# A change to a kernel

A Trainium2 kernel in Tile for eight cores. Each change is traced through the code before it is run; then its result is given, and at the end why.

## The inputs

From the reference program:

~~~python
kernel_name = 'mk_seq_postln_d1_jaxref_r4_25c299'
_drawn_inputs = setup_float32
def setup_float32(seed: int=0):
    np.random.seed(seed)
    _w = jnp.asarray
    def _L0_attn_setup():
        import jax, jax.numpy as jnp
        import numpy as np
        EPS = 1.1920929e-07
        NUM_HEADS = 16
        SOFTCAP = 50.0
        def rms_norm(x):
            return x * jax.lax.rsqrt(jnp.mean(x * x, axis=-1, keepdims=True) + EPS)
        key = jax.random.key(0)
        ks = jax.random.split(key, 5)
        B, S, D = (2, 512, 256)
        x = jax.random.normal(ks[0], (B, S, D), dtype=jnp.float32)
        w_q = jax.random.normal(ks[1], (D, D), dtype=jnp.float32) * 0.02
        w_k = jax.random.normal(ks[2], (D, D), dtype=jnp.float32) * 0.02
        w_v = jax.random.normal(ks[3], (D, D), dtype=jnp.float32) * 0.02
        w_o = jax.random.normal(ks[4], (D, D), dtype=jnp.float32) * 0.02
        return {'x': x, 'w_q': w_q, 'w_k': w_k, 'w_v': w_v, 'w_o': w_o}
    _L0_attn_in = _L0_attn_setup()
    def _L0_ffn_setup():
        import jax, jax.numpy as jnp
        import numpy as np
        EMB = 256
        FF = 4 * EMB
        def _ternary(w):
            scale = jnp.maximum(jnp.mean(jnp.abs(w)), 1e-08)
            w_t = jnp.clip(jnp.round(w / scale), -1.0, 1.0)
            return w + jax.lax.stop_gradient(w_t - w)
        key = jax.random.key(0)
        kx, k1, k2, kb1, kb2 = jax.random.split(key, 5)
        x = jax.random.normal(kx, (4, 512, EMB), dtype=jnp.float32)
        lim1 = 1.0 / np.sqrt(EMB)
        lim2 = 1.0 / np.sqrt(FF)
        W1 = jax.random.uniform(k1, (FF, EMB), jnp.float32, -lim1, lim1)
        b1 = jax.random.uniform(kb1, (FF,), jnp.float32, -lim1, lim1)
        W2 = jax.random.uniform(k2, (EMB, FF), jnp.float32, -lim2, lim2)
        b2 = jax.random.uniform(kb2, (EMB,), jnp.float32, -lim2, lim2)
        return {'x': x, 'W1': W1, 'b1': b1, 'W2': W2, 'b2': b2}
    _L0_ffn_in = _L0_ffn_setup()
    _d = {'L0_attn_x': _L0_attn_in['x'], 'L0_attn_w_q': _L0_attn_in['w_q'], 'L0_attn_w_k': _L0_attn_in['w_k'], 'L0_attn_w_v': _L0_attn_in['w_v'], 'L0_attn_w_o': _L0_attn_in['w_o'], 'L0_ffn_W1': _L0_ffn_in['W1'], 'L0_ffn_b1': _L0_ffn_in['b1'], 'L0_ffn_W2': _L0_ffn_in['W2'], 'L0_ffn_b2': _L0_ffn_in['b2']}
    _x0 = _d['L0_attn_x']
    _d['L0_attn_x'] = jax.random.normal(jax.random.fold_in(jax.random.key(0), 1), (4, 1024, 256), dtype=_x0.dtype)
    del _x0
    return _d
def setup_float32(seed=0):
    import zlib
    import numpy as np
    out = dict(_drawn_inputs(seed))
    spreads = {}
    factors = {'L0_attn_w_q': 5.643,
     'L0_attn_w_k': 5.554,
     'L0_attn_w_v': 4.208,
     'L0_attn_w_o': 4.227,
     'L0_ffn_b1': 23.418,
     'L0_ffn_b2': 64.0}
    for name, (base, spread) in spreads.items():
        noise = np.random.default_rng([zlib.crc32(name.encode()), seed]).standard_normal(out[name].shape)
        drawn = base * np.exp(spread * noise) if base else spread * noise
        out[name] = jnp.asarray(drawn.astype(out[name].dtype))
    for name, factor in factors.items():
        out[name] = (out[name] * factor).astype(out[name].dtype)
    return out
def setup_inputs():
    return {k: jnp.asarray(v).astype(jnp.bfloat16) for k, v in setup_float32(0).items()}
~~~

## The kernel

This version passes the check below. Parts that the changes do not touch are left out, as marked.

~~~python
import math
import numpy as np
import ml_dtypes
import concourse.bass as bass
import concourse.tile as tile
from concourse import mybir
from concourse.libnrt import logical_to_physical_core_id, PhysicalAddress
from concourse.replica_groups import get_dma_mask_from_physical
BF = mybir.dt.bfloat16
F32 = mybir.dt.float32
F16 = mybir.dt.float16
ALU = mybir.AluOpType
ACT = mybir.ActivationFunctionType
AX = mybir.AxisListType
S = 1024
D = 256
NQ = 512
EPS_RMS = 1.1920929e-07
EPS_LN = 1e-5
CAP = 50.0
SHIFT = 4.0
LIMIT = 0.0
FF = 1024
ORDER = (0, 1, 2, 3)
def input_shard_spec():
    return {"L0_attn_x": (("core_a", "core_b"), None, None)}
def _consts():
    p = np.arange(128)
    b16 = (p[:, None] // 16 == p[None, :] // 16) / 16.0
    sel = np.zeros((4, 128, 128))
    for j in range(4):
        for i in range(16):
            for e in range(2):
                sel[e, 32 * j + i, 32 * j + 16 * e + i] = 1
                sel[2 + e, 32 * j + 16 + i, 32 * j + 16 * e + i] = 1
    i = np.arange(32)
    seen = [np.concatenate([2 * i[None, :] + r >= (p % 64)[:, None]] + 2 * [64 + 2 * i[None, :] + r >= p[:, None]], axis=1)
            for r in range(2)]
    par = np.zeros((128, 2))
    par[:, 0] = (p // 16) % 2 == 0
    par[:, 1] = (p // 16) % 2 == 1
    b = np.concatenate([b16, *seen, sel[0], sel[1], sel[2], sel[3]], axis=1)
    hide = np.concatenate([-4.0 * (np.arange(256)[None, :] > 2 * p[:, None] + r) for r in range(2)], axis=1)
    return b.astype(ml_dtypes.bfloat16), par.astype(np.float32), hide.astype(ml_dtypes.bfloat16)
def _plan(t):
    full = []
    for c in range(t):
        for j in range(4):
            bank = []
            for i in range(4):
                e, kb = divmod(4 * c + i, 2 * t)
                bank.append((e, kb, 128 * i, 0, 128, False))
            full.append((j, bank))
    diag = []
    for j in range(4):
        bank = [(e, 2 * t, 64 * e, 64, 64, False) for e in range(2)]
        for u in range(2):
            at, q = 128 + 96 * u, 64 * u
            for e in range(2):
                bank.append((e, 2 * t + u, at, q, 32, True))
            for e in range(2):
                bank.append((e, 2 * t + u, at + 32 + 32 * e, q + 32, 32, False))
        diag.append((j, bank))
    groups = [(512, full[i:i + 2]) for i in range(0, len(full), 2)]
    return groups + [(320, diag[0:2]), (320, diag[2:4])]
def kernel(tc, ins, outs):
# ... lines 67 to 70 left out
    par_r = pid % 2
# ... lines 72 to 76 left out
    with ExitStack() as ctx, tc.manual_schedule():
        cst = ctx.enter_context(tc.sbuf_pool(name="cst", bufs=1))
        big = ctx.enter_context(tc.sbuf_pool(name="big", bufs=1))
        wk = ctx.enter_context(tc.sbuf_pool(name="wk", bufs=2))
        ident_t = cst.tile([128, 128], BF, name="ident_t")
        warm = cst.tile([128, 512], BF, name="warm")
        eps_r = cst.tile([128, 1], F32, name="eps_r")
        shift = cst.tile([128, 1], F32, name="shift")
        mhalf = cst.tile([128, 1], F32, name="mhalf")
        junk = cst.tile([128, 1], F32, name="junk")
# ... lines 87 to 91 left out
        ident = ident_t[:]
        c_b = cst.tile([128, 832], BF, name="c_b")
        c_p = cst.tile([128, 2], F32, name="c_p")
        c_h = cst.tile([128, 256], BF, name="c_h")
        b16 = c_b[:, 0:128]
        xb = big.tile([128, 8, D], BF, name="xb")
        xv = x[0].rearrange("(k p) d -> p k d", p=128)
        wq = big.tile([128, 2, D], BF, name="wq")
        wkk = big.tile([128, 2, D], BF, name="wkk")
        wv = big.tile([128, 2, D], BF, name="wv")
        wo = big.tile([128, 2, D], BF, name="wo")
        w1tn = big.tile([128, 2, 2048], BF, name="w1tn")
        w1 = w1tn[:, 0, :].rearrange("p (t d) -> p t d", t=8)
        w2 = big.tile([128, 2, FF], BF, name="w2")
        xq = big.tile([128, 4, D], BF, name="xq")
# ... lines 107 to 119 left out
        b1 = cst.tile([128, FF], BF, name="b1")
        b1c = cst.tile([8, 128], BF, name="b1c")
        b1T = cst.tile([128, 8], F32, name="b1T")
        b2 = cst.tile([128, D], BF, name="b2")
        ones_f = cst.tile([128, 128], F32, name="ones_f")
        ones_r = cst.tile([128, 256], BF, name="ones_r")
        vaug = big.tile([128, 8, 16, 32], BF, name="vaug")
        vlow = big.tile([128, 8, 16, 32], BF, name="vlow")
# ... lines 128 to 137 left out
        recv = [big.tile([128, 8, D], BF, name=f"recv{t}") for t in range(4)]
        cc = ctx.enter_context(tc.collective(
            replica_groups=[list(range(8))], shared_outs=[r[:] for r in recv], sems=4))
        xT = big.tile([128, 2, S], BF, name="xT")
        wqT = big.tile([128, 2, D], BF, name="wqT")
        wkT = big.tile([128, 2, D], BF, name="wkT")
        wvT = big.tile([128, 2, D], BF, name="wvT")
        woT = big.tile([128, 2, D], BF, name="woT")
        kT = big.tile([128, 2, S], BF, name="kT")
        qf = big.tile([128, 2, NQ], BF, name="qf")
        qx = [big.tile([128, 2, NQ], BF, name=f"qx{e}") for e in range(2)]
        kz = big.tile([128, 2, 8, 128], BF, name="kz")
        msk = cst.tile([128, 96], BF, name="msk")
        low = cst.tile([128, 96], F16, name="low")
        with tc.psum_pool(name="pro", bufs=1) as pro, tc.sbuf_pool(name="prow", bufs=3) as prow:
            def bank(dt, cols, tag="bank", bufs=6):
                return pro.tile([128, cols], dt, name=tag, tag=tag, bufs=bufs)
            def transpose_w(w, wT, tag="bank", bufs=6):
                ps = bank(BF, 1024, tag, bufs)
                for t in range(2):
                    for kt in range(2):
                        nc.tensor.transpose(ps[:, kt * 256 + t * 128: kt * 256 + t * 128 + 128],
                                            w[:, t, kt * 128:(kt + 1) * 128], ident)
                nc.vector.tensor_copy(out=wT[:], in_=ps[:, 0:512].rearrange("p (k d) -> p k d", k=2))
            def transpose_x(half):
                for kt in range(2):
                    ps = bank(BF, 1024)
                    for bk in range(4):
                        nc.tensor.transpose(ps[:, bk * 128:(bk + 1) * 128], xb[:, half * 4 + bk, kt * 128:(kt + 1) * 128], ident)
                    nc.vector.tensor_copy(out=xT[:, kt, half * 512:(half + 1) * 512], in_=ps[:, 0:512])
            wps = bank(F32, 512)
            for _ in range(5):
                nc.tensor.matmul(wps[:], warm[:, 0:128], warm[:], start=True, stop=True)
            transpose_w(wkk, wkT)
            transpose_x(0)
            xTq = xT[:].rearrange("p k (i two) -> p k i two", two=2)
            def project(u):
                kind, T, half = u["kind"], u["T"], u["half"]
                ps = u["ps"] = bank(F32, 512, u["tag"], u["bufs"])
                for kt in range(2):
                    if kind == "k":
                        nc.tensor.matmul(ps[:], wkT[:, kt, T * 128:(T + 1) * 128], xT[:, kt, half * 512:(half + 1) * 512],
                                         start=kt == 0, stop=kt == 1)
                if kind == "q":
                    for Tq in range(2):
                        for kt in range(2):
                            rhs = xTq[:, kt, half * 256:(half + 1) * 256, bass.ds(par_r, 1)].rearrange("p i o -> p (i o)")
                            nc.tensor.matmul(ps[:, 256 * Tq:256 * Tq + 256], wqT[:, kt, Tq * 128:(Tq + 1) * 128], rhs,
                                             start=kt == 0, stop=kt == 1)
                u["sq"] = prow.tile([128, 512], BF, name="sq")
                nc.scalar.activation(out=u["sq"][:], in_=ps[:], func=ACT.Square)
            def norm(u):
                kind, T, half, ps = u["kind"], u["T"], u["half"], u["ps"]
                ms = bank(F32, 512, u["tag"], u["bufs"])
                nc.tensor.matmul(ms[:], b16, u["sq"][:], start=True, stop=True)
                rs = prow.tile([128, 512], F32, name="rs")
                nc.scalar.activation(out=rs[:], in_=ms[:], func=ACT.Abs_reciprocal_sqrt, bias=eps_r[:])
                if kind == "k":
                    dst = kT[:, T, half * 512:(half + 1) * 512]
                    nc.vector.tensor_tensor(out=dst, in0=ps[:], in1=rs[:], op=ALU.mult)
                    eng = nc.vector if (T, half) == (0, 0) else nc.gpsimd
                    low = dst.rearrange("p (k c) -> p k c", c=128)[:, :, 0:64]
                    for e in range(2):
                        eng.tensor_scalar(out=kz[:, T, 4 * half:4 * half + 4, 64 * e:64 * e + 64], in0=low,
                                          scalar1=c_p[:, e:e + 1], scalar2=None, op0=ALU.mult)
                else:
                    dst = qf[:, :, half * 256:(half + 1) * 256]
                    nc.vector.tensor_tensor(out=dst, in0=ps[:].rearrange("p (t i) -> p t i", t=2),
                                            in1=rs[:].rearrange("p (t i) -> p t i", t=2), op=ALU.mult)
                    for e in range(2):
                        nc.vector.tensor_scalar(out=qx[e][:, :, half * 256:(half + 1) * 256], in0=dst,
                                                scalar1=c_p[:, e:e + 1], scalar2=None, op0=ALU.mult)
            units = [dict(kind=k, T=T, half=h, tag="bank", bufs=6)
                     for h in range(2) for k, T in (("k", 0), ("k", 1), ("q", 0))]
            units[-1].update(tag="late", bufs=2)
            project(units[0])
            project(units[1])
            transpose_w(wq, wqT)
            transpose_x(1)
            norm(units[0])
            project(units[2])
            norm(units[1])
            project(units[3])
            norm(units[2])
            project(units[4])
            nc.vector.tensor_copy(
                out=msk[:].unsqueeze(1),
                in_=c_b[:, 128:320].rearrange("p (two i) -> p two i", two=2)[:, bass.ds(par_r, 1), :])
            norm(units[3])
            project(units[5])
            norm(units[4])
            transpose_w(wv, wvT)
            norm(units[5])
        psum = ctx.enter_context(tc.psum_pool(name="ps", bufs=1, reuse_waits="tile"))
        w1T = big.tile([128, 2, FF], BF, name="w1T")
        w2T = big.tile([128, 8, D], BF, name="w2T")
        def values(kb2):
            ps = psum.tile([128, 512], F32, name="v", tag="m", bufs=2)
            for u in range(2):
                kb = kb2 * 2 + u
                for kt in range(2):
                    nc.tensor.matmul(ps[:, u * 256:(u + 1) * 256], xT[:, kt, kb * 128:(kb + 1) * 128],
                                     wvT[:, kt, :], start=kt == 0, stop=kt == 1)
            nc.vector.tensor_copy(out=vaug[:, kb2 * 2:kb2 * 2 + 2, :, 0:16],
                                  in_=ps[:].rearrange("p (u h i) -> p u h i", u=2, h=16))
            for e in range(2):
                nc.gpsimd.tensor_copy(
                    out=vlow[64 * e:64 * e + 64, 2 * kb2:2 * kb2 + 2].rearrange("p k (h e) i -> p k h e i", e=2)[:, :, :, e, :],
                    in_=vaug[0:64, 2 * kb2:2 * kb2 + 2].rearrange("p k (h e) i -> p k h e i", e=2)[:, :, :, e, :])
        def wo_weights():
            ps = psum.tile([128, 1024], BF, name="m", tag="m", bufs=2)
            for t in range(2):
                for kt in range(2):
                    nc.tensor.transpose(ps[:, kt * 256 + t * 128: kt * 256 + t * 128 + 128],
                                        wo[:, t, kt * 128:(kt + 1) * 128], ident)
            nc.tensor.transpose(ps[:, 512:520], b1c[:], ident[0:8, 0:8])
            nc.vector.tensor_copy(out=woT[:], in_=ps[:, 0:512].rearrange("p (k d) -> p k d", k=2))
            nc.vector.tensor_copy(out=b1T[:], in_=ps[:, 512:520])
        def ternary(w, tn, nm):
            flat = w.rearrange("p a b -> p (a b)")
            sums = cst.tile([128, 4], F32, name=f"sum{nm}")
            tot = cst.tile([128, 1], F32, name=f"tot{nm}")
            thr = cst.tile([128, 3], F32, name=f"thr{nm}")
            def absolute(pc):
                nc.vector.tensor_reduce(out=sums[:, pc:pc + 1], in_=flat[:, pc * 512:(pc + 1) * 512], axis=AX.X, op=ALU.add,
                                        apply_absolute_value=True)
            def total():
                nc.vector.tensor_reduce(out=tot[:], in_=sums[:], axis=AX.X, op=ALU.add)
            def threshold():
                pt = psum.tile([128, 512], F32, name="m", tag="m", bufs=2)
                nc.tensor.matmul(pt[:, 0:1], ones_f[:], tot[:], start=True, stop=True)
                nc.vector.tensor_scalar(out=thr[:, 0:1], in0=pt[:, 0:1], scalar1=1.0 / (FF * D), scalar2=1e-8, op0=ALU.mult, op1=ALU.max)
                nc.vector.tensor_scalar(out=thr[:, 1:2], in0=thr[:, 0:1], scalar1=0.5, scalar2=None, op0=ALU.mult)
                nc.vector.tensor_scalar(out=thr[:, 2:3], in0=thr[:, 0:1], scalar1=-0.5, scalar2=None, op0=ALU.mult)
            def cut(pc):
                sl = slice(pc * 512, (pc + 1) * 512)
                neg = wk.tile([128, 512], BF, name="neg")
                nc.vector.tensor_scalar(out=neg[:], in0=flat[:, sl], scalar1=thr[:, 2:3], scalar2=None, op0=ALU.is_lt)
                nc.vector.scalar_tensor_tensor(out=tn[:, sl], in0=flat[:, sl], scalar=thr[:, 1:2], in1=neg[:],
                                               op0=ALU.is_gt, op1=ALU.subtract)
            return absolute, total, threshold, cut
        def w1_transpose(t1, kt):
            t1v = t1.rearrange("p (t d) -> p t d", t=8)
            ps = psum.tile([128, 1024], BF, name="m", tag="m", bufs=2)
            for ft in range(8):
                nc.tensor.transpose(ps[:, ft * 128:(ft + 1) * 128], t1v[:, ft, kt * 128:(kt + 1) * 128], ident)
            nc.vector.tensor_copy(out=w1T[:, kt, :], in_=ps[:])
        def w2_transpose(t2, f4):
            t2v = t2.rearrange("p (t f) -> p t f", t=2)
            ps = psum.tile([128, 1024], BF, name="m", tag="m", bufs=2)
            for u in range(4):
                for ot in range(2):
                    nc.tensor.transpose(ps[:, u * 256 + ot * 128:u * 256 + ot * 128 + 128],
                                        t2v[:, ot, (f4 * 4 + u) * 128:(f4 * 4 + u + 1) * 128], ident)
            nc.vector.tensor_copy(out=w2T[:, f4 * 4:(f4 + 1) * 4, :], in_=ps[:].rearrange("p (u d) -> p u d", u=4))
# ... lines 293 to 295 left out
        def make_tile(t):
# ... lines 297 to 303 left out
            c.yT = [big.tile([128, 2, 128], BF, name=f"yT{t}{T}") for T in range(2)]
            c.zT = wk.tile([128, 2, 128], BF, name="zT", bufs=4)
            c.h = wk.tile([128, 8, 128], F32, name="h", bufs=3) if t != ORDER[-1] else None
            c.hT = wk.tile([128, 8, 128], BF, name="hT", bufs=4)
# ... lines 308 to 312 left out
        def scores(g):
            sc = g.sc = psum.tile([128, 2, 512], F32, name="sc", tag="sc", bufs=2)
            for i in range(len(g.banks[0][1])):
                for b, (j, bank) in enumerate(g.banks):
                    e, kb, col, q0, w, shared = bank[i]
                    q0 += 128 * g.c.t
                    if shared and e:
                        continue
                    keys = kz[32 * j:32 * j + 32, g.T, kb, :] if shared else kT[32 * j:32 * j + 32, g.T, kb * 128:(kb + 1) * 128]
                    rhs = qf if shared else qx[e]
                    nc.tensor.matmul(sc[:, b, col:col + w], keys, rhs[32 * j:32 * j + 32, g.T, q0:q0 + w], start=True, stop=True)
        def tanh(g, st):
            if st.th is None:
                st.th = wk.tile([128, 3072], F16, name="th", bufs=3)
            n = g.cols * len(g.banks)
            g.at = st.size
            st.size += n
            nc.scalar.activation(out=st.th[:, g.at:g.at + n].rearrange("p (b w) -> p b w", w=g.cols),
                                 in_=g.sc[:, 0:len(g.banks), 0:g.cols], func=ACT.Tanh, scale=1.0 / (4.0 * CAP))
            if st is steps[-1]:
                v = st.th[:, g.at:g.at + n].rearrange("p (b w) -> p b w", w=g.cols)
                v = v[:, :, 128:320].rearrange("p b (u w) -> p b u w", u=2)
                nc.vector.tensor_tensor(out=v, in0=v, op=ALU.add,
                                        in1=low[:].unsqueeze(1).unsqueeze(1).to_broadcast([128, len(g.banks), 2, 96]))
        def exps(st):
            st.pt = wk.tile([128, 3072], BF, name="pt", bufs=3)
            nc.scalar.activation(out=st.pt[:, 0:st.size], in_=st.th[:, 0:st.size], func=ACT.Exp, scale=CAP, bias=shift[:])
            for g in st.groups:
                g.p = st.pt[:, g.at:g.at + g.cols * len(g.banks)].rearrange("p (b w) -> p b w", w=g.cols)
                if g.cols == 320 and st is not steps[-1]:
                    v = g.p[:, :, 128:320].rearrange("p b (u w) -> p b u w", u=2)
                    nc.vector.tensor_tensor(out=v, in0=v, op=ALU.mult,
                                            in1=msk[:].unsqueeze(1).unsqueeze(1).to_broadcast([128, len(g.banks), 2, 96]))
        def pairs(groups):
            out = []
            for g in groups:
                if out and len(out[-1]) == 1 and out[-1][0].T == g.T and out[-1][0].c is g.c and out[-1][0].cols == g.cols \
                        and not {j for j, _ in out[-1][0].banks} & {j for j, _ in g.banks}:
                    out[-1].append(g)
                else:
                    out.append([g])
            return out
        def pv(groups):
            for pair in pairs(groups):
                c, T = pair[0].c, pair[0].T
                if c.acc[T] is None:
                    c.acc[T] = psum.tile([128, 2, 256], F32, name="acc", tag="acc", bufs=2)
                acc = c.acc[T]
                for i in range(len(pair[0].banks[0][1])):
                    for g, b, j, bank in [(g, b, j, bank) for g in pair for b, (j, bank) in enumerate(g.banks)]:
                        e, kb, col, q0, w, shared = bank[i]
                        h = 8 * T + 2 * j + e
                        c.left[T] -= 1
                        first = (T, j) not in c.seen
                        c.seen.add((T, j))
                        val = vlow if shared else vaug
                        nc.tensor.matmul(acc[32 * j:32 * j + 32, e, q0:q0 + w], val[:, kb, h, :],
                                         g.p[:, b, col:col + w], start=first, stop=c.left[T] < 4,
                                         skip_group_check=True)
                if c.left[T] == 0:
                    ev = c.evs[T] = wk.tile([128, 2, 128], BF, name="ev", bufs=3)
                    nc.vector.tensor_copy(out=ev[:], in_=acc[:, :, 0:128])
                    if c.t != ORDER[-1] or T == 0:
                        push(on_pe, 2, normalize, c, T)
        def normalize(c, T):
            ev = c.evs[T]
            yl = psum.tile([128, 2, 128], F32, name="m", tag="m", bufs=2)
            for k in (1, 0):
                for e in range(2):
                    nc.tensor.matmul(yl[:, k, :], selv[:, 2 * k + e, :], ev[:, e, :], start=e == 0, stop=e == 1)
            rl = wk.tile([128, 128], F32, name="rl")
            nc.vector.reciprocal(out=rl[:], in_=yl[:, 1, :])
            nc.vector.tensor_tensor(out=c.yT[T][:, 0, :], in0=yl[:, 0, :], in1=rl[:], op=ALU.mult)
            if T == 1:
                push(on_pe, 2, attn_out, c)
        unsafe = []
        drm = ctx.enter_context(tc.tile_pool(name="drm", bufs=1, space=bass.MemoryType.DRAM))
        flag = cst.tile([1, 1], mybir.dt.int32, name="flag")
        DECIDERS = [mybir.EngineType.PE, mybir.EngineType.Pool]
        def check():
            sq = big.tile([128, 2, S], mybir.dt.int16, name="sq")
            for i, src in enumerate((kT[:, 0, :], kT[:, 1, :], qf[:].rearrange("p a b -> p (a b)"))):
                nc.gpsimd.tensor_tensor(out=sq[:, min(i, 1), :].bitcast(BF), in0=src, in1=src, op=ALU.mult)
                if i:
                    nc.gpsimd.tensor_tensor(out=sq[:, 0, :], in0=sq[:, 0, :], in1=sq[:, 1, :], op=ALU.max)
            n = S // 2
            while n:
                nc.gpsimd.tensor_tensor(out=sq[:, 0, 0:n], in0=sq[:, 0, 0:n], in1=sq[:, 0, n:2 * n], op=ALU.max)
                n //= 2
            most = cst.tile([1, 1], F32, name="most")
            nc.gpsimd.tensor_reduce(out=most[:], in_=sq[:, 0, 0:1].bitcast(BF), axis=AX.C, op=ALU.max)
            nc.gpsimd.tensor_scalar(out=flag[:], in0=most[:], scalar1=LIMIT, scalar2=None, op0=ALU.is_gt)
            push(on_pe, 14, decide)
        def decide():
            unsafe.append(nc.values_load(flag[0:1, 0:1], engines=DECIDERS, min_val=0, max_val=1))
            for arm in tc.Switch({mybir.EngineType.Pool: unsafe[0]}, 2):
                if arm:
                    exact()
        def exact():
            pool = nc.gpsimd
            qd = drm.tile([D, NQ], BF, name="qd")
            kd = drm.tile([D, S], BF, name="kd")
            vd = drm.tile([16, S, 16], BF, name="vd")
            yd = drm.tile([128, D], BF, name="yd")
            num = big.tile([128, 2], F32, name="num")
            kv = xb[:].rearrange("p a b -> p (a b)")
            prod = w1tn[:].rearrange("p a b -> p (a b)").bitcast(F32)
            qb = big.tile([128, 16], BF, name="qb")
            u = big.tile([128, S], F32, name="ue")
            w = big.tile([128, 256], F32, name="we")
            y = big.tile([128, 16], F32, name="y16")
            ye = big.tile([128, D], BF, name="ye")
            yt = big.tile([128, 128], BF, name="yt")
            pool.memset(num[:, 0:1], math.e)
            pool.memset(num[:, 1:2], -1.0)
            pool.dma_start(out=qd[:].rearrange("(T p) i -> p T i", p=128), in_=qf[:])
            pool.dma_start(out=kd[:].rearrange("(T p) i -> p T i", p=128), in_=kT[:])
            for kb in range(8):
                pool.dma_start(out=vd[:, kb * 128:(kb + 1) * 128, :].rearrange("h p d -> p h d"), in_=vaug[:, kb, :, 0:16])
            def fold(buf, n, op):
                while n > 1:
                    n //= 2
                    op(buf[:, 0:n], buf[:, n:2 * n])
            def add(a, b):
                pool.tensor_tensor(out=a, in0=a, in1=b, op=ALU.add)
            def larger(a, b):
                pool.tensor_tensor(out=a, in0=a, in1=b, op=ALU.subtract)
                pool.tensor_scalar(out=a, in0=a, scalar1=0.0, scalar2=None, op0=ALU.max)
                add(a, b)
            def power(buf):
                pool.tensor_tensor(out=buf, in0=num[:, 0:1].to_broadcast([128, 128]), in1=buf, op=ALU.pow)
            for c in tiles:
                for h in range(16):
                    pool.dma_start(out=qb[:], in_=qd[16 * h:16 * h + 16, 128 * c.t:128 * c.t + 128].rearrange("d i -> i d"))
                    blocks = [u[:, 128 * b:128 * b + 128] for b in range(2 * c.t + 2)]
                    for b, ub in enumerate(blocks):
                        kb = kv.rearrange("p (d k) -> p d k", d=16)
                        pd = prod.rearrange("p (d k) -> p d k", d=16)
                        pool.dma_start(out=kb, in_=kd[16 * h:16 * h + 16, 128 * b:128 * b + 128].unsqueeze(0).to_broadcast([128, 16, 128]))
                        pool.tensor_tensor(out=pd, in0=kb, in1=qb[:].unsqueeze(2).to_broadcast([128, 16, 128]), op=ALU.mult)
                        fold(pd, 16, add)
                        pool.tensor_scalar(out=ub, in0=pd[:, 0], scalar1=2.0 / (4.0 * CAP), scalar2=None, op0=ALU.mult)
                        power(ub)
                        pool.tensor_scalar(out=ub, in0=ub, scalar1=1.0, scalar2=None, op0=ALU.add)
                        pool.tensor_tensor(out=ub, in0=ub, in1=num[:, 1:2].to_broadcast([128, 128]), op=ALU.pow)
                        pool.tensor_scalar(out=ub, in0=ub, scalar1=-2.0, scalar2=1.0, op0=ALU.mult, op1=ALU.add)
                    pool.tensor_tensor(out=u[:, 256 * c.t:256 * c.t + 256], in0=u[:, 256 * c.t:256 * c.t + 256], in1=c_h[:], op=ALU.add)
                    top, den = w[:, 0:128], w[:, 128:256]
                    pool.tensor_copy(out=top, in_=blocks[0])
# ... lines 462 to 488 left out
        def moments(src):
            st = wk.tile([128, 6], F32, name="st", bufs=4)
            nc.vector.bn_stats(out=st[:], in_=src)
            return st
        def spread(st):
            mv = wk.tile([128, 2], F32, name="mv", bufs=4)
            ve = wk.tile([128, 1], F32, name="ve", bufs=4)
            rstd = wk.tile([128, 1], F32, name="rstd", bufs=4)
            nc.vector.bn_aggr(out=mv[:], in_=st[:])
            nc.vector.tensor_scalar(out=ve[:], in0=mv[:, 1:2], scalar1=EPS_LN, scalar2=None, op0=ALU.add)
            nc.gpsimd.tensor_tensor(out=rstd[:], in0=ve[:], in1=mhalf[:], op=ALU.pow)
            return mv, rstd
        def project_out(c, halves):
            if 0 in halves:
                c.wops = psum.tile([128, 512], F32, name="m", tag="m", bufs=2)
            for J in halves:
                nc.tensor.matmul(c.wops[:, 0:256], c.yT[J][:, bass.ds(unsafe[0], 1), :].rearrange("p o q -> p (o q)"), woT[:, J, :],
                                 start=J == 0, stop=J == 1)
        def attn_out(c):
            project_out(c, (0, 1) if c is not cz else (1,))
            wops = c.wops
            c.r = wk.tile([128, 256], F32, name="r", bufs=3)
            nc.vector.tensor_tensor(out=c.r[:], in0=wops[:, 0:256], in1=xq[:, c.t, :], op=ALU.add)
            c.st = moments(c.r[:])
            if c is not cz:
                c.st = spread(c.st)
                push(on_dve, 1, normed_rows, c)
        def normed_rows(c):
            mv, rstd = c.st
            c.zb = wk.tile([128, 256], BF, name="zb", bufs=3)
            nc.vector.tensor_scalar(out=c.zb[:], in0=c.r[:], scalar1=mv[:, 0:1], scalar2=rstd[:], op0=ALU.subtract, op1=ALU.mult)
            c.z = wk.tile([128, 256], F32, name="z", bufs=4)
            if c is not cz:
                nc.gpsimd.tensor_scalar(out=c.z[:], in0=c.r[:], scalar1=mv[:, 0:1], scalar2=rstd[:], op0=ALU.subtract, op1=ALU.mult)
            push(on_pe, 1, turned_rows, c)
        def turned_rows(c):
            tp = psum.tile([128, 1024], BF, name="m", tag="m", bufs=2)
            for kt in range(2):
                nc.tensor.transpose(tp[:, kt * 128:(kt + 1) * 128], c.zb[:, kt * 128:(kt + 1) * 128], ident)
            nc.vector.tensor_copy(out=c.zT[:], in_=tp[:, 0:256].rearrange("p (k q) -> p k q", k=2))
            if c is not cz:
                nc.gpsimd.tensor_tensor(out=c.z[:], in0=c.z[:], in1=b2[:], op=ALU.add)
                push(on_pe, 1, hidden, c, 0)
                push(on_pe, 2, hidden, c, 4)
        def bias(hp, f):
            for u in range(2):
                nc.tensor.matmul(hp[:, u, :], b1[:, (f + u) * 128:(f + u + 1) * 128], ones_r[:, 0:128], start=u == 0, stop=False,
                                 skip_group_check=True)
        def up(hp, c, f, biased=False):
            for u in range(2 if biased else 4):
                for kt in range(2):
                    nc.tensor.matmul(hp[:, u, :], w1T[:, kt, (f + u) * 128:(f + u + 1) * 128], c.zT[:, kt, :],
                                     start=kt == 0 and not biased, stop=kt == 1, skip_group_check=biased)
        def hidden(c, f):
            hp = psum.tile([128, 4, 128], F32, name="m", tag="m", bufs=2)
            up(hp, c, f)
            nc.vector.tensor_tensor(out=c.h[:, f:f + 4, :], in0=hp[:], in1=b1T[:, f:f + 4].unsqueeze(2).to_broadcast([128, 4, 128]),
                                    op=ALU.add)
        def down(fp, c, f, biased=False):
            for ft in range(f, f + 4):
                nc.tensor.matmul(fp, c.hT[:, ft, :], w2T[:, ft, :], start=ft == 0 and not biased, stop=ft == 7)
        def residual(fp, c):
            c.r2 = wk.tile([128, 256], F32, name="r2", bufs=4)
            nc.vector.tensor_tensor(out=c.r2[:], in0=fp, in1=c.z[:], op=ALU.add)
        def result(c):
            mv, rstd = c.scale
            c.ob = big.tile([128, D], BF, name=f"ob{c.t}")
            nc.vector.tensor_scalar(out=c.ob[:], in0=c.r2[:], scalar1=mv[:, 0:1], scalar2=rstd[:], op0=ALU.subtract, op1=ALU.mult)
        def ship(cs):
            for arm in tc.SwitchCoreId([mybir.EngineType.Pool, mybir.EngineType.SP], n=256):
                rank = arm.logical % 8
                root = logical_to_physical_core_id(arm.logical - rank, arm.node_id_4, trn_type="TRN2")
                pa = PhysicalAddress.from_phys(root, node_id=arm.node_id_4)
                mask = get_dma_mask_from_physical(int(arm) % 128, root)
                use = [e for e in range(16) if mask >> e & 1][:8]
                for c in cs if rank else ():
                    cc.remote_dma(recv[c.t][:, rank, :], c.ob[:], remote_sem=cc.sems[c.t], pid=pa.pnc,
                                  routing_id=pa.rid, dma_engine_mask=sum(1 << e for e in use))
                if rank == 0:
                    if ca in cs:
                        cc.wait_entry_barrier(synchronizes=[r[:] for r in recv])
                    for c in cs:
                        nc.gpsimd.tensor_copy(out=recv[c.t][:, 0, :], in_=c.ob[:])
                        cc.wait_inc(cc.sems[c.t], 56, acquire=[recv[c.t][:]])
                        ov = out[:, 256 * c.t:256 * (c.t + 1), :].rearrange("b (p two) d -> p b (two d)", two=2)
                        rv = recv[c.t][:].rearrange("p (b two) d -> p b (two d)", two=2)
                        nc.sync.dma_start(out=ov, in_=rv)
        slots = [0]
        on_pe, on_dve = [], []
        def push(queue, delay, f, *a):
            queue.append((slots[0] + delay, f, a))
        def slot():
            slots[0] += 1
            for queue in (on_dve, on_pe):
                for i, (ready, f, a) in enumerate(queue):
                    if ready <= slots[0] and (f is not hidden or weights_done) and (f is not attn_out or unsafe) \
                            and (f is not decide or weights_done):
                        del queue[i]
                        f(*a)
                        break
        weights_done = []
        def weight_chain(w, tn, nm, transposes, then):
            absolute, total, threshold, cut = ternary(w, tn, nm)
            def sums(pc):
                absolute(pc)
                if pc < 3:
                    push(on_dve, 1, sums, pc + 1)
                else:
                    total()
                    push(on_pe, 1, limit)
            def limit():
                threshold()
                push(on_dve, 1, cuts, 0)
            def cuts(pc):
                cut(pc)
                if pc < 3:
                    push(on_dve, 1, cuts, pc + 1)
                else:
                    push(on_pe, 1, turn, 0)
            def turn(k):
                transposes(tn, k)
                if k == 0:
                    push(on_pe, 1, turn, 1)
                else:
                    then()
            push(on_dve, 1, sums, 0)
        for kb2 in range(1, 4):
            push(on_pe, 4 * kb2 - 3, values, kb2)
        push(on_pe, 2, check)
        push(on_pe, 2, wo_weights)
        tn2 = big.tile([128, 2048], BF, name="tn2")
        weight_chain(w1, w1tn[:, 1, :], "1", w1_transpose, lambda: (
            weights_done.append(1), weight_chain(w2[:], tn2[:], "2", w2_transpose, lambda: None)))
        tiles = [make_tile(t) for t in ORDER]
        groups = []
        for c in tiles:
            for T in range(2):
                for cols, banks in c.plan:
                    g = Group()
                    g.c, g.T, g.cols, g.banks = c, T, cols, banks
                    groups.append(g)
        steps = []
        for i, g in enumerate(groups):
            n = g.cols * len(g.banks)
            if i in (0, 2, len(groups) - 2) or steps[-1].cols + n > 3072:
                st = Step()
                st.groups, st.cols, st.size, st.th = [], 0, 0, None
                steps.append(st)
            steps[-1].groups.append(g)
            steps[-1].cols += n
        nc.gpsimd.tensor_scalar(out=low[:], in0=msk[:], scalar1=4.0, scalar2=-4.0, op0=ALU.mult, op1=ALU.add)
        todo = list(groups[2:])
        def advance(st, before):
            n = len(st.groups)
            before = pairs(before)
            for i, g in enumerate(st.groups):
                tanh(g, st)
                if todo:
                    scores(todo.pop(0))
                for pair in before[i * len(before) // n:(i + 1) * len(before) // n]:
                    pv(pair)
                slot()
        scores(groups[0])
        scores(groups[1])
        values(0)
        for g in steps[0].groups:
            tanh(g, steps[0])
            scores(todo.pop(0))
        ca, cb, cd, cz = tiles
        for k, st in enumerate(steps):
            before = steps[k - 1].groups if k else []
            if k + 1 < len(steps):
                advance(steps[k + 1], before)
            else:
                while on_pe or on_dve:
                    slot()
                hp = [psum.tile([128, 2, 128], F32, name=f"hp{f}", tag=tag, bufs=2) for f, tag in ((0, "sc"), (1, "acc"))]
                fpa = psum.tile([128, 256], F32, name="fpa", tag="sc", bufs=2)
                for f in range(2):
                    bias(hp[f][:], 2 * f)
                wps = psum.tile([128, 512], F32, name="wps", tag="m", bufs=2)
                for _ in range(4):
                    nc.tensor.matmul(wps[:], warm[:, 0:128], warm[:], start=True, stop=True)
                pv(before)
            exps(st)
# ... lines 674 to 678 left out
        hp.append(psum.tile([128, 4, 128], F32, name="hp2", tag="acc", bufs=2))
        for _ in range(2):
            nc.tensor.matmul(hp[2][:].rearrange("p a b -> p (a b)"), warm[:, 0:128], warm[:], start=True, stop=True)
        bias(hp[2][:], 4)
        down(fpa[:], ca, 0)
# ... lines 684 to 688 left out
        fpb = psum.tile([128, 256], F32, name="fpb", tag="m", bufs=2)
        down(fpb[:], cb, 0)
        down(fpb[:], cb, 4)
        fpd = psum.tile([128, 256], F32, name="fpd", tag="sc", bufs=2)
# ... lines 693 to 695 left out
        off = wk.tile([128, 1], F32, name="off")
# ... lines 697 to 711 left out
        fpz = psum.tile([128, 256], F32, name="fpz", tag="m", bufs=2)
        nc.tensor.matmul(fpz[:], ident, b2[:], start=True, stop=False)
        hp.append(psum.tile([128, 2, 128], F32, name="hp3", tag="m", bufs=2))
# ... lines 715 to 726 left out
~~~

## The check

Each version is built for the chip and then run in the instruction-level simulator with its race detector on. The run must end, and the outputs must be finite and agree with the reference within bounds. A version can fail by a data race, a semaphore race, a deadlock, NaN or inf, wrong values, a read of memory that it has not written, or a refusal by the build. The simulator fills memory that was never written with NaN and refuses most reads of bytes that still belong to an earlier tile. Tile gives a tile its slot at its first write; tiles of one tag take their slots in the order in which the code first writes them, while other ready work may be reordered; a deadlock over slots is found when the kernel is built.

## Change 1, to the kernel above

~~~diff
--- before.py
+++ after.py
@@ -19,7 +19,7 @@
 EPS_LN = 1e-5
 CAP = 50.0
 SHIFT = 4.0
-LIMIT = 0.0
+LIMIT = 18.0
 FF = 1024
 ORDER = (0, 1, 2, 3)
 def input_shard_spec():
@@ -195,10 +195,9 @@
                 if kind == "k":
                     dst = kT[:, T, half * 512:(half + 1) * 512]
                     nc.vector.tensor_tensor(out=dst, in0=ps[:], in1=rs[:], op=ALU.mult)
-                    eng = nc.vector if (T, half) == (0, 0) else nc.gpsimd
                     low = dst.rearrange("p (k c) -> p k c", c=128)[:, :, 0:64]
                     for e in range(2):
-                        eng.tensor_scalar(out=kz[:, T, 4 * half:4 * half + 4, 64 * e:64 * e + 64], in0=low,
+                        nc.vector.tensor_scalar(out=kz[:, T, 4 * half:4 * half + 4, 64 * e:64 * e + 64], in0=low,
                                           scalar1=c_p[:, e:e + 1], scalar2=None, op0=ALU.mult)
                 else:
                     dst = qf[:, :, half * 256:(half + 1) * 256]
@@ -207,28 +206,75 @@
                     for e in range(2):
                         nc.vector.tensor_scalar(out=qx[e][:, :, half * 256:(half + 1) * 256], in0=dst,
                                                 scalar1=c_p[:, e:e + 1], scalar2=None, op0=ALU.mult)
-            units = [dict(kind=k, T=T, half=h, tag="bank", bufs=6)
-                     for h in range(2) for k, T in (("k", 0), ("k", 1), ("q", 0))]
-            units[-1].update(tag="late", bufs=2)
+            units = [dict(kind=k, T=T, half=0, tag="bank", bufs=6) for k, T in (("k", 0), ("k", 1), ("q", 0))]
             project(units[0])
             project(units[1])
             transpose_w(wq, wqT)
-            transpose_x(1)
             norm(units[0])
             project(units[2])
             norm(units[1])
-            project(units[3])
             norm(units[2])
-            project(units[4])
             nc.vector.tensor_copy(
                 out=msk[:].unsqueeze(1),
                 in_=c_b[:, 128:320].rearrange("p (two i) -> p two i", two=2)[:, bass.ds(par_r, 1), :])
-            norm(units[3])
-            project(units[5])
-            norm(units[4])
-            transpose_w(wv, wvT)
-            norm(units[5])
         psum = ctx.enter_context(tc.psum_pool(name="ps", bufs=1, reuse_waits="tile"))
+        def turn_wv():
+            ps = psum.tile([128, 1024], BF, name="m", tag="m", bufs=2)
+            for t in range(2):
+                for kt in range(2):
+                    nc.tensor.transpose(ps[:, kt * 256 + t * 128: kt * 256 + t * 128 + 128],
+                                        wv[:, t, kt * 128:(kt + 1) * 128], ident)
+            nc.vector.tensor_copy(out=wvT[:], in_=ps[:, 0:512].rearrange("p (k d) -> p k d", k=2))
+        def turn_x():
+            ps = psum.tile([128, 1024], BF, name="m", tag="m", bufs=2)
+            for kt in range(2):
+                for bk in range(4):
+                    nc.tensor.transpose(ps[:, kt * 512 + bk * 128:kt * 512 + bk * 128 + 128],
+                                        xb[:, 4 + bk, kt * 128:(kt + 1) * 128], ident)
+            nc.vector.tensor_copy(out=xT[:, :, 512:1024], in_=ps[:].rearrange("p (k c) -> p k c", k=2))
+        spare = big.tile([128, S], F32, name="spare")
+        def late_project(u):
+            ps = psum.tile([128, 512], F32, name="m", tag="m", bufs=2)
+            if u["kind"] == "k":
+                for kt in range(2):
+                    nc.tensor.matmul(ps[:], wkT[:, kt, u["T"] * 128:u["T"] * 128 + 128], xT[:, kt, 512:1024],
+                                     start=kt == 0, stop=kt == 1)
+            else:
+                for T in range(2):
+                    for kt in range(2):
+                        rhs = xTq[:, kt, 256:512, bass.ds(par_r, 1)].rearrange("p i o -> p (i o)")
+                        nc.tensor.matmul(ps[:, 256 * T:256 * T + 256], wqT[:, kt, T * 128:T * 128 + 128], rhs,
+                                         start=kt == 0, stop=kt == 1)
+            raw = u["raw"] = wk.tile([128, 512], F32, name="raw", bufs=2) if u["T"] == 0 else spare[:, 0:512]
+            nc.vector.tensor_copy(out=raw[:], in_=ps[:])
+            sq = u["sq"] = wk.tile([128, 512], BF, name="neg")
+            nc.gpsimd.tensor_tensor(out=sq[:], in0=raw[:], in1=raw[:], op=ALU.mult)
+            push(on_pe, 2, late_square, u)
+        def late_square(u):
+            ms = psum.tile([128, 512], F32, name="m", tag="m", bufs=2)
+            nc.tensor.matmul(ms[:], b16, u["sq"][:], start=True, stop=True)
+            rs = u["rs"] = wk.tile([128, 512], F32, name="lrs", bufs=1)
+            nc.vector.tensor_scalar(out=rs[:], in0=ms[:], scalar1=EPS_RMS, scalar2=None, op0=ALU.add)
+            nc.gpsimd.tensor_tensor(out=rs[:], in0=rs[:], in1=mhalf[:].to_broadcast([128, 512]), op=ALU.pow)
+            push(on_dve, 2, late_norm, u)
+        def late_norm(u):
+            T, raw, rs = u["T"], u["raw"], u["rs"]
+            if u["kind"] == "k":
+                dst = kT[:, T, 512:1024]
+                nc.vector.tensor_tensor(out=dst, in0=raw[:], in1=rs[:], op=ALU.mult)
+                low = dst.rearrange("p (k c) -> p k c", c=128)[:, :, 0:64]
+                for e in range(2):
+                    nc.vector.tensor_scalar(out=kz[:, T, 4:8, 64 * e:64 * e + 64], in0=low,
+                                            scalar1=c_p[:, e:e + 1], scalar2=None, op0=ALU.mult)
+                if T == 1:
+                    push(on_pe, 1, check)
+            else:
+                dst = qf[:, :, 256:512]
+                nc.vector.tensor_tensor(out=dst, in0=raw[:].rearrange("p (t i) -> p t i", t=2),
+                                        in1=rs[:].rearrange("p (t i) -> p t i", t=2), op=ALU.mult)
+                for e in range(2):
+                    nc.vector.tensor_scalar(out=qx[e][:, :, 256:512], in0=dst,
+                                            scalar1=c_p[:, e:e + 1], scalar2=None, op0=ALU.mult)
         w1T = big.tile([128, 2, FF], BF, name="w1T")
         w2T = big.tile([128, 8, D], BF, name="w2T")
         def values(kb2):
@@ -418,7 +464,7 @@
             kv = xb[:].rearrange("p a b -> p (a b)")
             prod = w1tn[:].rearrange("p a b -> p (a b)").bitcast(F32)
             qb = big.tile([128, 16], BF, name="qb")
-            u = big.tile([128, S], F32, name="ue")
+            u = spare
             w = big.tile([128, 256], F32, name="we")
             y = big.tile([128, 16], F32, name="y16")
             ye = big.tile([128, D], BF, name="ye")
@@ -614,8 +660,9 @@
             push(on_dve, 1, sums, 0)
         for kb2 in range(1, 4):
             push(on_pe, 4 * kb2 - 3, values, kb2)
-        push(on_pe, 2, check)
-        push(on_pe, 2, wo_weights)
+        for i, (kind, T) in enumerate((("q", 0), ("k", 0), ("k", 1))):
+            push(on_pe, 2 + i, late_project, dict(kind=kind, T=T))
+        push(on_pe, 5, wo_weights)
         tn2 = big.tile([128, 2048], BF, name="tn2")
         weight_chain(w1, w1tn[:, 1, :], "1", w1_transpose, lambda: (
             weights_done.append(1), weight_chain(w2[:], tn2[:], "2", w2_transpose, lambda: None)))
@@ -650,6 +697,8 @@
                 slot()
         scores(groups[0])
         scores(groups[1])
+        turn_wv()
+        turn_x()
         values(0)
         for g in steps[0].groups:
             tanh(g, steps[0])
~~~

### Trace

1. The diff, in order.
 - `LIMIT` goes from 0.0 to 18.0.
 - `norm`: the `kz` masks of half 0 all go to `nc.vector`.
 - `units` keeps half 0 only; the half-1 projections, `transpose_x(1)` and `transpose_w(wv, wvT)` leave the prologue.
 - New: `turn_wv`, `turn_x`, `spare` (4 KiB), `late_project`, `late_square`, `late_norm`. They use PSUM tag "m" (2), and wk tags "raw" (2), "neg" (2) and "lrs" (1).
 - `exact`: `u = spare`, replacing the "ue" tile.
 - Queue: three `late_project` entries at delays 2, 3, 4; `wo_weights` at 5; `check` is pushed from `late_norm`.
 - `turn_wv()` and `turn_x()` come before `values(0)`.

2. `LIMIT` feeds only `is_gt` in `check`, so it decides whether `flag` is 0 or 1. With 0.0 any nonzero square takes the `exact` arm. With 18.0 the ordinary arm can be taken. The lines that make the second `yT` plane are left out, so nothing more can be said of `exact`. The tanh path is used in the main work either way.

3. The masks on VectorE: `kz` for half 0 is `tensor_scalar` from SBUF into SBUF, with a `[128,1]` scalar from `c_p`. Legal, and written before any `scores` in the code.

4. `turn_wv` writes 512 BF columns of a 2 KiB "m" tile. `turn_x` writes kt*512 + bk*128, so 0 to 1023, exactly one bank. The copy fills `xT[:, :, 512:1024]`. `wvT` is written ahead of `values(0)`, and `xT` half 1 ahead of `values(2)` and `late_project`. Neither is read early.

5. Engine legality of the late chain. `raw` is copied out of PSUM by VectorE; GpSimd squares the SBUF copy into BF. `late_square` reads PSUM on VectorE and runs `pow` on GpSimd over SBUF, with `mhalf` broadcast, as `spread` already does at one column. The Trainium skill, on PSUM, bars GpSimd from PSUM; none of these operands lies there. `spare[:, 0:512]` accepts `raw[:]` as an access pattern. `spare` holds k1's raw values until `late_norm`; `check`, and so `decide`, is pushed after that, so the `exact` reuse comes later.

6. The queue by hand. At the start `on_pe` is values1 (1), values2 (5), values3 (9), q (2), k0 (3), k1 (4), wo (5). A call of `slot()` increments, then takes the first ready entry of each list.
 - Slot 1: values1.
 - Slot 2: `late_project` q, pushing `late_square` q ready at 4, at the tail behind wo.
 - Slot 3: k0, its square ready at 5.
 - Slot 4: k1, its square ready at 6.
 - Slot 5: values2 comes first in the list.
 - Slot 6: values3 is not ready; wo precedes the square of q.
 - Slot 7: `late_square` q, pushing `late_norm` q on `on_dve`, ready at 9.
 - Slot 8: `late_square` k0, its norm ready at 10.
 - Slot 9: `late_norm` q, the first writer of `qf` and `qx` columns 256:512; values3 on the other list.
 - Slot 10: `late_norm` k0 and `limit`. Slot 11: square of k1. Slot 13: `late_norm` k1.

7. Can the small tags take this? "neg" has two slots and three `sq` tiles: k1's square at slot 4 must wait for the matmul of q at slot 7. GpSimd work written after it includes the `vlow` copies of values2, but `pv` between slots 4 and 7 reads tile 0 only, key blocks 0 and 1, whose copies are earlier. That wait does not close a cycle. "lrs" has one slot: k0's VectorE write at slot 8 needs q's tile released, and its last reader is `late_norm` q at slot 9, later on VectorE. If the written order were kept strictly, that would be a cycle. Ready work may be reordered, and `late_norm` q can go ahead of the blocked write; what `tc.manual_schedule()` does here is not shown. This stays a possible deadlock, not a certain one.

8. When are the half-1 queries first read? With `_plan(t)` per tile (the `c.plan` assignment is in left-out lines of `make_tile`, but `_plan` has this one evident use), t=0 gives 2 groups per T, 4 in all: 0 to 3. t=1 gives 4 full entries, so 2 + 2 groups per T: 4 to 11. Tile 2 therefore starts at group 12, with a full group. Its query offset is `q0 += 128 * g.c.t`, which is 256. `scores` then reads `qx[e][32*j:32*j+32, 0, 256:384]`.

9. In which trip is group 12 scored? `scores(groups[0])` and `scores(groups[1])` run first. `steps[0]` has groups 0 and 1, because `i == 2` starts a new step, so its loop pops groups 2 and 3. Each trip of `advance` then does `tanh`, pops one group, does `pv`, and calls `slot()` last. Trip 1 pops group 4 and ends with slot 1; trip 5 pops 8; trip 9 pops 12 and only then calls slot 9.

10. So the code issues the matmuls of group 12, reading `qx[0]` columns 256:384, before the call that writes them. Is there another writer? `norm` of q now runs for half 0 only and fills `half * 256:(half + 1) * 256`, that is 0:256. The removed `units` entry with `half=1` was the writer. No printed line presets `qx`, which is allocated after the left-out setup lines. Dependencies follow written order, so the later write is ordered behind the read, not ahead of it. Reordering cannot put it right: the matmul has no dependence on that write.

11. The key side of the late work: tile 2's diagonal groups use key blocks 4 and 5 and start at group 16, trip 13. `late_norm` k0 (slot 10) precedes that. T=1 diagonals start at group 22, trip 19, well after slot 13. Only the queries are late, by one trip.

12. Weighing. The read of `qx` columns 256:384 in trip 9, before slot 9 writes them, is met on every schedule and touches bytes never written. The "lrs" ring of one is a possible build deadlock, depending on how strictly VectorE order is kept, and ranks second. The forecast is a read of never-written memory.

Verdict before the run: it reads memory that it has not written, or goes out of bounds (chance of passing: 4 in 100).

### Result

The version deadlocked.

~~~text
concourse.bass_interp.DeadlockException: Deadlock detected!
Tile lrs_655 (needed by I-656, InstTensorScalarPtr from kernel.py::257) is waiting for a slot of tag 'lrs' (without tag= or offset=, a tile's tag is its name) of pool 'wk' (bufs=1); all of that tag's slots are held by lrs_589.
If the tiles on a line above must be live at the same time, raise bufs= for their tag or give some of them another tag.
Core 0, ins I-657, InstTensorTensor from kernel.py::258 deadlocked waiting for instruction I-656, InstTensorScalarPtr from kernel.py::257 to complete in instruction I-657
Core 0, ins I-677, InstTensorTensor from kernel.py::273 deadlocked waiting for instruction I-656, InstTensorScalarPtr from kernel.py::257 to start in instruction I-677
Core 0, ins I-678, InstTensorScalarPtr from kernel.py::276 deadlocked waiting for instruction I-677, InstTensorTensor from kernel.py::273 to complete in instruction I-678
Core 0, ins I-679, InstTensorScalarPtr from kernel.py::276 deadlocked waiting for instruction I-677, InstTensorTensor from kernel.py::273 to complete in instruction I-679
Core 0, ins I-679, InstTensorScalarPtr from kernel.py::276 deadlocked waiting for instruction I-678, InstTensorScalarPtr from kernel.py::276 to start in instruction I-679
Core 0, ins I-685, InstTensorCopy from kernel.py::287 deadlocked waiting for instruction I-679, InstTensorScalarPtr from kernel.py::276 to start in instruction I-685
Core 0, ins I-686, InstTensorCopy from kernel.py::290 deadlocked waiting for instruction I-685, InstTensorCopy from kernel.py::287 to complete in instruction I-686
Core 0, ins I-686, InstTensorCopy from kernel.py::290 deadlocked waiting for instruction I-657, InstTensorTensor from kernel.py::258 to start in instruction I-686
Core 0, ins I-687, InstTensorCopy from kernel.py::290 deadlocked waiting for instruction I-685, InstTensorCopy from kernel.py::287 to complete in instruction I-687
Core 0, ins I-687, InstTensorCopy from kernels/tile_own_9b2e9165
~~~

## Trying a fix

Step 7 found this: k0's write of lrs_655 (I-656) needs lrs_589, whose reader in `late_norm` q, I-677, waits in queue order for I-656 to start. The message ends cut. Running that norm at slot 8, ahead of `late_square` k0, mends this and step 10's late queries.

~~~diff
--- before.py
+++ after.py
@@ -257,5 +257,5 @@
             nc.vector.tensor_scalar(out=rs[:], in0=ms[:], scalar1=EPS_RMS, scalar2=None, op0=ALU.add)
             nc.gpsimd.tensor_tensor(out=rs[:], in0=rs[:], in1=mhalf[:].to_broadcast([128, 512]), op=ALU.pow)
-            push(on_dve, 2, late_norm, u)
+            push(on_dve, 1, late_norm, u)
         def late_norm(u):
             T, raw, rs = u["T"], u["raw"], u["rs"]
~~~

`slot()` serves `on_dve` first, so q's norm precedes k0's square in slot 8; k0's norm moves to slot 9, and k1's square stays at 11 and norm at 13. One "lrs" slot then suffices, without more SBUF. `qx` is filled before trip 9 scores group 12. The remaining risk is the later `check`, due at slot 14, with `decide` no earlier than 28, and left-out tail lines; a pass is more likely than not. Chance of passing: 76 in 100.

The patched version was refused by the build.

~~~text
(TensorTensor: I-915)Source Kernel "test_kernel:timed_kernel"File "kernel.py",line 443 [ERROR] [NCC_EBIR039] Integer operation max with dtype int16 not supported on Pool engine - This operation/dtype combination is not supported on Pool engine. Bitwise ops (and, or, xor, not) are only supported on DVE for 32-bit integers. abs_value_int is a unary op and not valid for TensorTensor.
~~~

### A second try, on top of the first

The deadlock is gone; the first try's cause held for it, and a build refusal shows instead. I-915, a TensorTensor at line 443, is the first `op=ALU.max` in `check`: `sq` is int16 and the engine is `nc.gpsimd`, and the message bars that pair. The halving loop at line 446 has the same operation. The change copied both lines unaltered, so no changed operand sets this off; why the earlier version was accepted is not shown. A repair has to take the same maxima without an integer max on Pool. The squares are already bfloat16 and nonnegative, so a float max orders them as the int16 one did. `exact` avoids a two-tensor max on its Pool engine too, which favours VectorE over only changing the dtype.

~~~diff
--- before.py
+++ after.py
@@ -437,15 +437,15 @@
         DECIDERS = [mybir.EngineType.PE, mybir.EngineType.Pool]
         def check():
-            sq = big.tile([128, 2, S], mybir.dt.int16, name="sq")
+            sq = big.tile([128, 2, S], BF, name="sq")
             for i, src in enumerate((kT[:, 0, :], kT[:, 1, :], qf[:].rearrange("p a b -> p (a b)"))):
-                nc.gpsimd.tensor_tensor(out=sq[:, min(i, 1), :].bitcast(BF), in0=src, in1=src, op=ALU.mult)
+                nc.gpsimd.tensor_tensor(out=sq[:, min(i, 1), :], in0=src, in1=src, op=ALU.mult)
                 if i:
-                    nc.gpsimd.tensor_tensor(out=sq[:, 0, :], in0=sq[:, 0, :], in1=sq[:, 1, :], op=ALU.max)
+                    nc.vector.tensor_tensor(out=sq[:, 0, :], in0=sq[:, 0, :], in1=sq[:, 1, :], op=ALU.max)
             n = S // 2
             while n:
-                nc.gpsimd.tensor_tensor(out=sq[:, 0, 0:n], in0=sq[:, 0, 0:n], in1=sq[:, 0, n:2 * n], op=ALU.max)
+                nc.vector.tensor_tensor(out=sq[:, 0, 0:n], in0=sq[:, 0, 0:n], in1=sq[:, 0, n:2 * n], op=ALU.max)
                 n //= 2
             most = cst.tile([1, 1], F32, name="most")
-            nc.gpsimd.tensor_reduce(out=most[:], in_=sq[:, 0, 0:1].bitcast(BF), axis=AX.C, op=ALU.max)
+            nc.gpsimd.tensor_reduce(out=most[:], in_=sq[:, 0, 0:1], axis=AX.C, op=ALU.max)
             nc.gpsimd.tensor_scalar(out=flag[:], in0=most[:], scalar1=LIMIT, scalar2=None, op0=ALU.is_gt)
             push(on_pe, 14, decide)
~~~

No integer max is left on Pool, and `sq` keeps its size because both dtypes take two bytes. `flag` still comes from the largest square and is compared with the same `LIMIT`. The maxima add VectorE waits on Pool's products, but each follows its producer in written order, so no cycle is expected. The new risks are another Pool operation that the build refuses after this one, and values or races that no run has yet reached. Chance of passing: 72 in 100.

The patched version passed the check.

The deadlock is gone, and the check passes after the second try; the patched version was not run on a chip. It cures both reported faults. It gives up one slot between Pool's `pow` and the norm for q and k0 (k1's norm stays in slot 13), and moves the maxima to VectorE. `bufs=2` on "lrs" would break the ring but leave step 10's late queries, which no run tested alone. The second try changed dtype and engine together, so no run shows whether either alone would do. "No integer max is left" covers only the printed lines.

## Why change 1 failed

A new tile of a one-slot tag may not be written ahead of the old tile's last reader on the same in-order engine. The rule comes from the message and fits `tc.manual_schedule()`. Before the change no such ring existed: `norm` wrote and read each `rs` in one call, from `prow` with `bufs=3`.

The second rule is the build's refusal, as the message puts it for this TensorTensor: integer `max` with dtype int16 is not supported on Pool. Nothing printed shows why the same lines passed before.

On a chip. The build stops while the instructions are being ordered, so no program exists and nothing reaches a chip.

The trace in hindsight. Step 7 found the cycle on "lrs", then lowered it to "a possible deadlock, not a certain one" with "Ready work may be reordered". It left open what the printed `tc.manual_schedule()` does; the message shows that VectorE did not lift the later multiply over the blocked write. Step 6's own slots 8 and 9 give the fatal order. Step 7 also says that `pv` between slots 4 and 7 reads tile 0 only. The second step holds groups 2, 3 and 4, and the `pv` of group 4, which belongs to tile 1, comes only in trip 9, so this holds. It reads key blocks 0 and 1, so the step's finding on "neg" is not changed.

Step 12 then ranked an uninitialised read first, although a slot cycle stops the build before any read can run.

Steps 8 to 10 recount correctly: group 12 is scored in trip 9, before slot 9 writes `qx` columns 256:512. No run reported that second fault. The patched version does not have it, since q's `late_norm` now runs in slot 8. No step weighed the int16 `max` on Pool in `check`, which the diff leaves unaltered and the build refused once the deadlock was gone.

To carry over. When a hand-ordered kernel gains a tag with a delayed reader, list the first write of the tile that needs a slot back (with `bufs=1`, the next tile) and the last read of the tile that holds it, in written order on their engine; if the write comes first on that same queue under `tc.manual_schedule()`, treat it as a build deadlock.
